# A change to a kernel

A Trainium2 kernel in raw Bass. Each change is traced through the code before it is run; then its result is given, and at the end why.

## The kernel

This version passes the check below. Parts that the changes do not touch are left out, as marked.

~~~python
# ... lines 1 to 4 stand in the diff
F32 = mybir.dt.float32
BF16 = mybir.dt.bfloat16
ALU = mybir.AluOpType
ACT = mybir.ActivationFunctionType
AX_X = mybir.AxisListType.X
AX_XY = mybir.AxisListType.XY
P = 128
NB = 4
T = 512
NT = T // P
H = 16
HD = P // H
GH = 4
NG = H // GH
PARTS = 3
STACK = HD * PARTS * PARTS
ALIBI = 2 * PARTS
# ... lines 22 to 26 left out
FLT_MAX = 3.0e38
# ... lines 28 to 35 left out
LAYERS = [
    dict(phase=L1_ATTN, kv=H, scale=P ** -0.5, causal=False, rope=None, alibi=False),
    dict(phase=L2_ATTN, kv=H, scale=HD ** -0.5, causal=True, rope=0, alibi=False),
    dict(phase=L2_GQA, kv=NG, scale=HD ** -0.5, causal=True, rope=1, alibi=False),
    dict(phase=L3_ATTN, kv=NG, scale=1.0, causal=True, rope=None, alibi=True),
]
PREP_USES = [5 if c["rope"] is not None else 3 for c in LAYERS]
PREP_BASE = [sum(NB * n for n in PREP_USES[:i]) for i in range(4)]
# ... lines 44 to 46 left out
ST_ITEMS = [_CAUSAL if c["causal"] else _WHOLE for c in LAYERS]
S_ITEMS = [[(NT - 1 - t, js) for t, js in _CAUSAL] if c["causal"] else _WHOLE for c in LAYERS]
NI = [len(x) for x in S_ITEMS]
ITEM_BASE = [sum(NB * NG * n for n in NI[:i]) for i in range(4)]
S_ORDER = [[0, 1, 5] * 5 + [1] if n == 16 else ([0, 1, 5] * 4)[:n] for n in NI]
def s_back(L, i):
    order = S_ORDER[L] + S_ORDER[L][:i]
# ... lines 54 to 59 stand in the diff
    chain = next(c for c in CHAINS if L in c)
    at = chain.index(L)
    before = chain[at - 1] if at else None
    after = chain[at + 1] if at + 1 < len(chain) else None
    is_first, is_last = isinstance(b, int) and b == 0, isinstance(b, int) and b == NB - 1
    last_block = None if is_first and before is None else (before, NB - 1) if is_first else (L, b - 1)
    next_block = None if is_last and after is None else (after, 0) if is_last else (L, b + 1)
    prev = (L, b, g - 1) if g else last_block and (*last_block, NG - 1)
    follow = (L, b, g + 1) if g < NG - 1 else next_block and (*next_block, 0)
    ahead = (L, b, g + 2) if g < 2 else next_block and (*next_block, g - 2)
    return prev, follow, ahead, next_block if g == 0 else None, last_block
# ... lines 71 to 74 left out
FEEDS = {0: L1_MOE, 2: L2_MOE}
# ... lines 76 to 78 left out
def score_passes(L, b, g, i):
    ahead = neighbours(L, b, g)[2]
    if L and is_first(b) and g == 0 and any(L == c[0] for c in CHAINS):
        todo = [((L, 0, 1), k) for k in range(FIRST_S, NI[L])] + [(ahead, k) for k in range(NI[L])]
        twice = len(todo) - NI[L]
        return todo[2 * i:2 * i + 2] if i < twice else todo[twice + i:twice + i + 1]
    return [(ahead, i)] if ahead and i < NI[ahead[0]] else []
# ... lines 86 to 93 left out
EARLIER = dict(norm=(2, 1), stats2=(2, 1), norm2=(2, 3), xt=(2, 6), out=(2, 7))
# ... lines 95 to 107 left out
FFN_BANKS = [(0, 1, 5, 2)] + [(0, 1, 2, 3)] * (NB - 1)
TERNARY_ABS_AT, TERNARY_SUM_AT, TERNARY_AT, SLOPES_AT = (2, 0), (2, 1), (2, 8), (3, 12)
ROUTE = {
    0: dict(logits={(2, 1, 6): 0, (2, 3, 8): 1, (3, 2, 9): 2}, maxes={(2, 1, 8): 0, (2, 3, 9): 1, (3, 2, 10): 2},
# ... lines 112 to 118 left out
            scatter={(2, 2): [(0, 0, 4)], (2, 3): [(0, 4, 8)], (3, 0): [(1, 0, 4)], (3, 1): [(1, 4, 8)], (3, 3): [(2, 0, 8)]}),
    2: dict(logits={(2, 1, 6): 0, (2, 3, 8): 1, (3, 2, 9): 2}, maxes={}, exp={},
# ... lines 121 to 125 left out
            scatter={(2, 2): [(0, 0, 3)], (2, 3): [(0, 3, 6)], (3, 0): [(0, 6, 8), (1, 0, 2)], (3, 1): [(1, 2, 8)], (3, 3): [(2, 0, 8)]}),
# ... lines 127 to 135 left out
SUM_TILE = {L1_MOE: {38: (0, 0), 39: (0, 1), 50: (1, 0), 51: (1, 1)}, L2_MOE: {31: (0, 0), 32: (0, 1), 44: (1, 0), 45: (1, 1)}}
# ... lines 137 to 142 left out
GATHER_FIRST = {L1_MOE: (4, 8), L2_MOE: (2, 5)}
LEFT_S = {1: list(range(6, 11)), 3: list(range(11))}
SECOND_STATS_ITEM, SECOND_NORM_ITEM, SECOND_XT_ITEM = {3: {0: 0, 1: 1}}, {3: 5}, {3: 9}
START_ROUTED_SUM, START_ROUTED_STATS = {(1, 2): (2, 0), (1, 3): (2, 1), (3, 1): (3, 0), (3, 2): (3, 1)}, {(1, 4): 0, (1, 5): 1, (3, 3): 0, (3, 4): 1}
START_ROUTED_NORM, START_ROUTED_XT, START_ROUTED_OUT = {(1, 9): 2, (3, 8): 3}, {(2, 2): 2, (3, 9): 3}, {(2, 3): 2, (3, 10): 3}
UP_BANKS = (0, 1, 3)
GROUPS, GROUP_BLOCKS = 2, 2
# ... lines 150 to 164 left out
QUAD = [q for p in ROUTED for q in quads_of(p)]
ROUTED_NO = [sum(x[1] is not None for x in QUAD[:q]) for q in range(len(QUAD) + 1)]
# ... lines 167 to 170 left out
def is_routed(q):
    return QUAD[q][1] is not None
def group_no(q):
    return ROUTED.index(QUAD[q][0]) * GROUPS + QUAD[q][1]
def part_no(p, b):
    return ROUTED.index(p) * NB + b
# ... lines 177 to 187 left out
def rows_landed(rq):
    counts = [x[3] for x in QUAD if x[1] is not None]
# ... lines 190 to 199 left out
for _n, _w in [("decay", 1), ("first", 1), ("mix", 1), ("ln1_w", 1), ("ln2_w", 1), ("bq", 1), ("bk", 1),
# ... lines 201 to 220 left out
def end_at(L, b):
    return EARLIER if is_last(b) and any(L == c[-1] for c in CHAINS) else LATER
def at_least(eng, sem, count):
    if isinstance(count, int) and count <= 0:
        return
    eng.wait_ge(sem, count)
def build(nc, d):
    ctx = ExitStack()
    with ctx:
        def sb(name, shape, dt=F32):
            return ctx.enter_context(nc.sbuf_tensor(name, shape, dt))
        def sem(name):
            return ctx.enter_context(nc.semaphore(name))
        bank = [ctx.enter_context(nc.psum_tensor(f"bank{i}", [P, T], F32)) for i in range(8)]
# ... lines 235 to 238 left out
        XT = sb("XT", [P, NB * T])
        XTS = sb("XTS", [P, T])
        WC = sb("WC", [P, W_TOTAL])
        CC = sb("CC", [P, C_TOTAL])
        RC = sb("RC", [P, R_TOTAL])
        ident = sb("ident", [P, P])
# ... lines 245 to 250 stand in the diff
        picked = picked_buf[:, :].rearrange("p (t k e) -> p t k e", k=2, e=E)
        WSEL, BSEL = picked_buf[:, 0:P], picked_buf[:, P:2 * P]
        tables = sb("tables", [P, 2, 2, T])
        MW = sb("MW", [P, max(E * SLAB[L2_MOE], NGATE * SLAB[L1_MOE])])
        MW1 = MW[:, 0:16 * P]
        hidden_bias = sb("hidden_bias", [NGATE * BIAS_ROWS, BIAS_COLS])
# ... lines 257 to 275 left out
        PT = [sb(f"PT{i}", [P, GH, T]) for i in range(2)]
        M = [sb(f"M{i}", [P, NT * GH]) for i in range(2)]
        MR = sb("MR", [P, NT * GH])
        MS = [sb(f"MS{i}", [P, NT, PARTS, GH], BF16) for i in range(2)]
# ... lines 280 to 330 left out
        XST = [PT[0][:, i, :] for i in range(2)]
        AS = [PT[0][:, 2 + i // 2, i % 2 * HID2:(i % 2 + 1) * HID2] for i in range(3)]
        strips = PT[0][:, 2:4, :].rearrange("p a b -> p (a b)")
        GATED_HALF = [strips[:, i * HIDDEN[L1_MOE]:(i + 1) * HIDDEN[L1_MOE]] for i in range(5)]
        HH = [PT[1][:, i // 2, i % 2 * HID2:(i % 2 + 1) * HID2] for i in range(4)]
        HT = [PT[1][:, 2 + i, :] for i in range(2)]
        XM0, XM, KM, KE = (PT[0][:, i, :] for i in range(4))
        SG, KV, RWKV, KF1 = (PT[1][:, i, :] for i in range(4))
# ... lines 339 to 348 left out
        HG = [PT[0][:, :, :], MW1.rearrange("p (a b) -> p a b", a=NT)]
        HT2 = PT[1]
# ... lines 351 to 361 left out
        ld_c, ld_w0 = sem("load_first"), sem("load_l0_weights")
        ld_x, ld_0, ld_w, ld_1, ld_t, ld_m1, ld_m2, ld_f = (sem("load_" + n) for n in
                                                            ("x", "l0", "weights", "l1", "tables", "moe1", "moe2", "ffn"))
        pool_const = sem("pool_const")
        pool_passed, pe_passed, dve_passed = sem("pool_passed"), sem("pe_passed"), sem("dve_passed")
        y_ready, y_added, var_ready, rstd_ready, normed, x_saved, xt_ready, xt_evac, out_done = (sem(n) for n in (
            "pe_y", "dve_y_added", "dve_var", "pool_rstd", "dve_normed", "pool_x_saved", "pe_xt", "act_xt", "dma_out"))
        z_sem, z2_sem, sel_ready, xm0_ready, xm_ready, kvr_ready, km_ready, ke_ready, rwkv_ready = (sem(n) for n in (
            "act_z", "dve_z", "dve_sel", "pool_xm0", "dve_xm", "pe_kvr", "dve_km", "act_ke", "dve_rwkv"))
        c0a, c0b, sg_ready = sem("act_cols0"), sem("dve_cols0"), sem("act_sigmoid")
        kv_ready, kf_ready, wkv_ready, gated, pick_ready = (sem(n) for n in ("dve_kv", "pool_kf", "dve_wkv", "pool_gated", "dve_pick"))
        (late_xm, late_k, late_km, late_ke, late_r, late_sg, late_v, late_kv, late_scan, late_den, late_num, late_inv, late_rwkv,
         late_y, late_added, late_var, late_rstd, late_n, late_xt_ready, late_xt, late_x) = (sem(n) for n in (
             "pool_late_xm", "pe_late_k", "dve_late_km", "act_late_ke", "pe_late_r", "act_late_tanh", "pe_late_v", "dve_late_kv",
             "dve_late_scan", "pool_late_den", "pool_late_num", "dve_late_inv", "pool_late_rwkv", "pe_late_y", "dve_late_added",
             "dve_late_var", "pool_late_rstd", "act_late_n", "pe_late_xt", "act_late_xt", "pool_late_x"))
        (proj_ready, prep_evac, parts_ready, parts_stored, v_placed, s_ready, max_done, m_split, mt_ready, m_evac,
         st_ready, exp_done, pv_done, o_evac, ot_ready, o_normed, ao_ready, ao_evac, xts_ready, alibi_rows) = (sem(n) for n in (
             "pe_proj", "prep_evac", "pool_parts", "dma_parts", "pool_v", "pe_scores", "dve_max", "dve_shift",
             "pe_shift", "act_shift", "pe_scores_t", "act_exp", "pe_pv", "act_o", "pe_o_t", "dve_o", "pe_ao", "act_ao",
# ... lines 382 to 387 stand in the diff
        lg_ready, gm_ready, ge_ready = sem("pe_logits"), sem("dve_gmax"), sem("act_gexp")
        ld_b, hidden_split, zx_ready = sem("load_hidden_bias"), sem("pool_hidden_bias"), sem("dve_shared")
        zeroed = sem("dma_zeroed")
        (picks_ready, rank_ready, slots_ready, tiles_ready, gidx_ready) = (sem(n) for n in (
            "dve_picks", "pe_rank", "dve_slots", "dve_tiles", "dve_gather_idx"))
        scattered = [sem(f"dma_scattered{i}") for i in range(GROUPS)]
        xs_landed = [sem(f"dma_xs{i}") for i in range(2)]
        ys_stored = [sem(f"dma_ys{i}") for i in range(2)]
        gathered = [sem(f"dma_gathered{i}") for i in range(2)]
        (xs_t, xst_ready, up_ready, half_ready, hh_ready, ht_ready, hte_ready, down_done, ys_ready) = (sem(n) for n in (
            "pe_xs_t", "act_xst", "pe_slot_up", "slot_half_hidden", "slot_hidden", "pe_slot_ht", "act_slot_ht", "pe_slot_down", "act_ys"))
        bias_split = sem("pool_up_bias")
        (qs_ready, qm_ready, fu_ready, fg_ready, fv_ready, fr_ready, fn_ready, ft_ready, ft_evac) = (sem(n) for n in (
# ... lines 401 to 407 left out
        def cc(name, i=0, rows=P):
# ... lines 409 to 424 left out
        def prep_uses(L):
            return ["q", "qs", "k", "ks", "v"] if LAYERS[L]["rope"] is not None else ["q", "k", "v"]
        def U(L, b, g):
            return (b + NB * L) * NG + g
        def half(L, b, g):
            return (b + NB * L) * 2 + g // 2
        def item(L, b, g, i=0):
            return (b * NG + g) * NI[L] + (ITEM_BASE[L] + i)
        def sequence(L, unit):
            for b in range(NB):
                for g in range(NG):
# ... lines 436 to 441 left out
        def prep_bank(L, b, what):
            if isinstance(b, int) and b == 0 and starts_chain(L):
                return bank[3 + "qkv".index(what)] if L == 0 else bank[7]
# ... lines 445 to 453 left out
        def q_from(L, t):
            return t * P if LAYERS[L]["causal"] else 0
        def k_to(L, t):
            return (t + 1) * P if LAYERS[L]["causal"] else T
        def masked_by_reduce(L, t):
            return LAYERS[L]["causal"] and k_to(L, t) > T // 2
        def v_slot(L, g, j):
            return g * GH + (0 if LAYERS[L]["kv"] == NG else j)
        def v_at(g):
            return (HD + 1) * (g % 2)
        def kv_slot(L, g, j):
            return g if LAYERS[L]["kv"] == NG else g * GH + j
        @block.sync
        def _(sp):
# ... lines 468 to 485 left out
            def later_loads(n):
                if n == 0:
                    sp.wait_ge(pool_const, 2)
                if n < 8:
                    for a in range(4 * (n % 4), 4 * (n % 4) + 4):
                        sp.dma_start(slots_x[n // 4].rearrange("(p a r) c -> p a (r c)", p=P, r=NT)[:, a, :], zeros).then_inc(zeroed, 16)
                    sp.dma_start(tables[:, n // 4, n // 2 % 2, n % 2 * (T // 2):(n % 2 + 1) * (T // 2)],
                                 d["tables"][n // 4, n // 2 % 2, :, n % 2 * (T // 2):(n % 2 + 1) * (T // 2)]).then_inc(ld_t, 16)
                    if n == 0:
                        sp.dma_start(slope[:, :], d["slopes"]).then_inc(ld_f, 16)
                    if n == 1:
# ... lines 497 to 502 stand in the diff
                    sp.wait_ge(ld_m1, LD_M1)
                    for e in range(NGATE):
                        sp.dma_start(MW[i:i + 1, e * SLAB[L1_MOE] + BIAS_AT:(e + 1) * SLAB[L1_MOE]].bitcast(BF16).rearrange("o (a b) -> o a b", b=BIAS_COLS),
                                     bias_split3[e * BIAS_ROWS:(e + 1) * BIAS_ROWS, i, :]).then_inc(ld_m1, 16)
                elif n - 8 < 3:
                    for e in range(3 * (n - 8), 3 * (n - 8) + 3):
                        at = slice(e * SLAB[L1_MOE], (e + 1) * SLAB[L1_MOE])
                        sp.dma_start(MW[:, at], d["m1_w"][:, at]).then_inc(ld_m1, 16)
            def store_parts(L, b):
                B = b + NB * L
                nk = LAYERS[L]["kv"] * HD
                for g in range(NG):
# ... lines 515 to 524 left out
            def load_stack(L, b, g):
                if not (L == 0 and isinstance(b, int) and b == 0):
                    if isinstance(b, int) and b == 0:
                        sp.wait_ge(st_ready, item(L - 1, NB - 1, g, NI[L - 1]))
                    else:
                        sp.wait_ge(st_ready, item(L, b - 1, g, NI[L]))
# ... lines 531 to 542 left out
            def routed_sp(p):
                for q, (layer, group, at, n) in enumerate(QUAD):
                    if layer != p or not is_routed(q):
                        continue
                    rq = ROUTED_NO[q]
                    if at == 0:
                        sp.wait_ge(tiles_ready, group_no(q) + 1)
                        sp.wait_ge(scattered[group], 16 * 2 * GROUP_TILES * (ROUTED.index(p) + 1))
# ... lines 551 to 554 left out
            def attention_sp(L):
                if LAYERS[L]["alibi"]:
# ... lines 557 to 562 left out
                    sp.dma_start(KS[STACK:STACK + ALIBI, 0:NG, :], d["kpos"]).then_inc(alibi_rows, 16)
# ... lines 564 to 568 left out
                def unit(L, b, g):
                    prev, follow, ahead, prep, end = neighbours(L, b, g)
                    if g == 0:
                        load_stack(L, b, 3)
                    if follow:
                        load_shift(*follow)
                    if prep:
                        store_parts(*prep)
                        load_stack(*prep, 0)
                    elif g >= 2 and ahead:
                        load_stack(ahead[0], ahead[1], g - 1)
                    if L == 0:
                        later_loads(b * NG + g)
# ... lines 582 to 595 left out
        def _(pool):
            g = nc.gpsimd
            def wait(sem, count):
                at_least(pool, sem, count)
# ... lines 600 to 605 left out
            g.iota(rev[:, :], pattern=[[-1, E]], base=E, channel_multiplier=0, allow_small_or_imprecise_dtypes=True)
            g.iota(chan_w[:, :], pattern=[[0, 1]], base=E * P, channel_multiplier=1, allow_small_or_imprecise_dtypes=True)
            g.memset(zeros, 0.0)
            g.iota(expert_no[:, :], pattern=[[1, E]], base=0, channel_multiplier=0, allow_small_or_imprecise_dtypes=True)
            g.iota(region[:, :], pattern=[[REGION, E]], base=0, channel_multiplier=0, allow_small_or_imprecise_dtypes=True)
            g.iota(slot_no[:, :], pattern=[[1, SLOT_TILES]], base=0, channel_multiplier=0, allow_small_or_imprecise_dtypes=True)
            g.memset(ones_bf[:, :], 1.0)
            g.memset(ones[:, :], 1.0).then_inc(pool_const, 1)
            def shifted(b):
# ... lines 615 to 618 left out
                g.tensor_tensor(XM0, xs, cols0[:, 0:1].to_broadcast([P, T]), ALU.mult).then_inc(xm0_ready, 1)
# ... lines 620 to 625 left out
            for gg in range(NG):
# ... lines 627 to 631 left out
            def post_root(p, b):
                n0 = norm_index(p, b)
                rstd(n0)
                if p == L2_GQA:
                    g.tensor_copy(blk(X1, b), YB[:, :, :].rearrange("p a b -> p (a b)")).then_inc(x_saved, 1)
            def post_save(p, b):
                pi = post_index(p, b)
                n0 = norm_index(p, b)
                if p in (L2_GQA, LAST):
                    return
                wait(normed, pi + 1) if len(NORMS[p]) == 1 else wait(var_ready, n0 + 2)
                if p in NEXT_BIAS:
                    if p == L0_MIX:
                        wait(sel_ready, 32)
                    bias = NEXT_BIAS[p]()
                    g.tensor_tensor(tiles(blk(X, b)), N1[:, :, :], bias.rearrange("p (a b) -> p a b", a=1).to_broadcast([P, NT, P]),
                                    ALU.add).then_inc(x_saved, 1)
                else:
                    g.tensor_copy(blk(X, b), N1[:, :, :].rearrange("p a b -> p (a b)")).then_inc(x_saved, 1)
                if len(NORMS[p]) == 2:
                    rstd(n0 + 1)
            def post(p, b):
                post_root(p, b)
                post_save(p, b)
# ... lines 656 to 672 left out
            def layer0_pool():
# ... lines 674 to 679 left out
                post_root(L0_MIX, 0)
                bonus(1)
                post_save(L0_MIX, 0)
# ... lines 683 to 685 left out
                prep_pool(0, 0, lambda: post_root(L0_MIX, 1))
                post_save(L0_MIX, 1)
                gate(2)
                post(L0_LINEAR, 1)
            def late_mix():
                b = NB - 1
                g.tensor_tensor(LXM, XTP[:, b, 1:T + 1], cc("mix").to_broadcast([P, T]), ALU.mult)
                g.tensor_tensor(LKV, XTP[:, b, 0:T], cols0[:, 0:1].to_broadcast([P, T]), ALU.mult)
# ... lines 694 to 724 left out
            def late_save(n, k):
                pool.wait_ge(late_n, 2 * n + k + 1)
                bias = rc("b_out") if k else BSEL
                g.tensor_tensor(tiles(blk(X, PRO + n)), N2[:, :, :], bias.rearrange("p (a b) -> p a b", a=1).to_broadcast([P, NT, P]),
                                ALU.add).then_inc(late_x, 1)
            def prep_pool(L, b, between=None):
                B = b + NB * L
                c = LAYERS[L]
                rope = c["rope"] is not None
                base = b * PREP_USES[L] + PREP_BASE[L]
                nk = c["kv"] * HD
                for i, (f, parts, n) in enumerate(((QF, PQ, P), (KF, PK, nk))):
                    x = "qk"[i]
                    if rope:
                        wait(prep_evac, base + 2 * i + 2)
                        g.tensor_tensor(f[0:n, :], RA[0:n, i, :], RB[0:n, i, :], ALU.add).then_inc(rotated, 1)
                        pool.drain()
                    else:
                        wait(prep_evac, base + i + 1)
                    wait(cast_done, B * 4 + 1 + CASTS[rope].index(x + "0" if rope else x))
# ... lines 745 to 747 left out
                    wait(cast_done, B * 4 + 1 + CASTS[rope].index(x + "1"))
                    pool.drain()
                    g.tensor_tensor(parts[0:n, 2, :], RA[0:n, i, :], parts[0:n, 1, :], ALU.subtract).then_inc(parts_ready, 1)
            def place_v(L, b, gg):
                c = LAYERS[L]
                n = GH if c["kv"] == H else 1
                wait(prep_evac, (b + 1) * PREP_USES[L] + PREP_BASE[L])
                wait(pv_done, (U(L, b, gg) - 3) * NT)
                g.tensor_copy(VA[:, :, gg * GH:gg * GH + n, v_at(gg):v_at(gg) + HD],
                              VST[:, :, gg * n * HD:(gg + 1) * n * HD].rearrange("p t (h e) -> p t h e", e=HD)
                              ).then_inc(v_placed, 1)
            def shift(L, b, gg):
                m = M[gg % 2][:, :].rearrange("p (t j) -> p t j", j=GH)
                r = MR[:, :].rearrange("p (t j) -> p t j", j=GH)
                to = MS[gg % 2]
                wait(max_done, item(L, b, gg, NI[L]))
                wait(mt_ready, U(L, b, gg) - 1)
                g.tensor_copy(to[:, :, 0, :], m)
                pool.drain()
                g.tensor_tensor(r, m, to[:, :, 0, :], ALU.subtract)
                pool.drain()
# ... lines 769 to 774 stand in the diff
                for gg in range(3):
                    place_v(L, 0, gg)
            def attention_pool(L):
                p = LAYERS[L]["phase"]
                if starts_chain(L):
# ... lines 780 to 786 stand in the diff
                    if prep:
                        prep_pool(*prep)
                    if L == 0 and b == 2 and gg == 0:
                        split_hidden_bias()
                    if L == 0 and (b, gg) == (0, 1):
                        late_save(0, 0)
# ... lines 793 to 799 left out
                    if p - 1 in ROUTED and is_first(b) and gg in (1, 3):
                        post_root(p - 1, 2 + gg // 2)
                    if p - 1 in ROUTED and is_first(b) and gg == 2:
                        post_save(p - 1, 2)
                    if gg == 1 and end:
                        post_root(LAYERS[end[0]]["phase"], end[1])
                    if gg == 2 and end:
                        post_save(LAYERS[end[0]]["phase"], end[1])
                    if gg == 2 and ahead:
                        place_v(ahead[0], ahead[1], 0)
                        place_v(ahead[0], ahead[1], 1)
                    if gg == 3 and ahead:
                        place_v(ahead[0], ahead[1], 2)
# ... lines 813 to 823 left out
                    if ahead:
                        shift(*ahead)
                    if L in ROUTE:
                        for part, first, end in ROUTE[L]["scatter"].get((b, gg), ()):
                            scatter(FEEDS[L], part, range(first, end))
                    if p - 1 in ROUTED and is_first(b) and gg == 1:
                        gather(p - 1, 3)
                    if p - 1 in ROUTED and is_first(b) and gg == 3:
                        post_save(p - 1, 3)
# ... lines 833 to 860 left out
            def scatter(p, b, some=range(2 * NT)):
                group = b // GROUP_BLOCKS
                before = LAYERS[BEFORE[p]]["phase"]
                rows = XG if p == L2_MOE else tiles(X[:, :], NB * NT)
                pool.wait_ge(slots_ready, part_no(p, b) + 1)
                pool.wait_ge(zeroed, 16 * 16 * GROUPS)
                if p == L1_MOE:
                    pool.wait_ge(x_saved, post_index(before, b) + 1)
                for n in some:
                    at, k = b * NT + n // 2, n % 2
                    g.indirect_dma_start(slots_x[group], bass.IndirectOffsetOnAxis(ap=IDXS[:, at, k:k + 1], axis=0),
                                         rows[:, at, :], None).then_inc(scattered[group], 16)
            def gather(p, b, some=range(2 * NT)):
                group = b // GROUP_BLOCKS
                no = ROUTED.index(p) * GROUPS + group
# ... lines 876 to 886 left out
            def routed_pool(p):
                post_root(LAYERS[BEFORE[p]]["phase"], NB - 1)
                post_save(LAYERS[BEFORE[p]]["phase"], NB - 1)
                scatter(p, 3)
                if p == L1_MOE:
                    split_up_bias()
                first, then = GATHER_FIRST[p]
                gather(p, 0)
                gather(p, 1, range(first))
                post_root(p, 0)
                gather(p, 1, range(first, then))
# ... lines 898 to 900 left out
                post_save(p, 0)
                for gg in range(3):
                    place_v(AFTER[p], 0, gg)
                post_root(p, 1)
                post_save(p, 1)
                shift(AFTER[p], 0, 0)
# ... lines 907 to 919 left out
            post_root(L3_ATTN, NB - 1)
            post_save(L3_ATTN, NB - 1)
            ffn_root(1)
            for b in range(2, NB):
                post_root(LAST, b - 2)
# ... lines 925 to 928 left out
        def _(act):
# ... lines 930 to 947 left out
            a.activation(cols0[:, 3:4], cc("first"), ACT.Exp).then_inc(c0a, 1)
# ... lines 949 to 972 left out
            def prep_act(L, b, what):
                c = LAYERS[L]
                B = b + NB * L
                base = b * PREP_USES[L] + PREP_BASE[L]
# ... lines 977 to 982 left out
                if what == "xts":
                    act.wait_ge(xt_evac, post_index(c["phase"] - 1, b) + 1)
                    at_least(act, proj_ready, base)
                    a.activation(XTS[:, :], blk(XT, b), ACT.Copy).then_inc(xts_ready, 1)
                elif what == "v":
                    if c["alibi"]:
                        return
                    act.wait_ge(proj_ready, base + PREP_USES[L])
                    at_least(act, v_placed, B * NG)
                    a.activation(VST[:, :, 0:nk], tiles(prep_bank(L, b, "v")[:, :])[:, :, 0:nk], ACT.Copy).then_inc(prep_evac, 1)
                elif what in ("q", "k"):
                    act.wait_ge(proj_ready, base + i + 1)
# ... lines 995 to 1022 left out
            def attention_act(L):
# ... lines 1024 to 1030 left out
                def unit(L, b, g):
                    u = U(L, b, g)
                    prev, follow, ahead, prep, end = neighbours(L, b, g)
                    for i, (kt, js) in enumerate(ST_ITEMS[L]):
                        q0 = q_from(L, kt)
                        w = T - q0
                        act.wait_ge(st_ready, item(L, b, g, i) + 1)
                        at_least(act, pv_done, u * NT + kt - 1)
                        a.activation(PT[kt % 2][:, js[0]:js[-1] + 1, q0:T],
                                     tiles(bank[st_bank(L, g, i)][:, 0:w * len(js)], len(js)), ACT.Exp,
                                     scale=c["scale"]).then_inc(exp_done, 1)
# ... lines 1042 to 1183 left out
        def _(dve):
# ... lines 1185 to 1208 left out
            def post_sum(p, b, ks=(0, 1)):
# ... lines 1210 to 1212 left out
                elif p in ROUTED:
                    dve.wait_ge(gathered[b % 2], 16 * 2 * NT * (ROUTED.index(p) * GROUPS + b // 2 + 1))
# ... lines 1215 to 1332 left out
            def late_dve(n, what):
# ... lines 1334 to 1336 left out
                if what == "scan_k":
                    dve.wait_ge(late_ke, 1)
                    v.tensor_tensor_scan(SA[:, 1, 1:T + 1], cols0[:, 2:3].to_broadcast([P, T]), LKE, 0.0, ALU.mult, ALU.add).then_inc(late_scan, 1)
# ... lines 1340 to 1343 left out
                if what == "scan_kv":
                    v.tensor_tensor_scan(SA[:, 0, 1:T + 1], cols0[:, 2:3].to_broadcast([P, T]), LKV, 0.0, ALU.mult, ALU.add).then_inc(late_scan, 1)
# ... lines 1346 to 1366 left out
            def prep_dve(L, b, i):
                c = LAYERS[L]
                B = b + NB * L
                base = b * PREP_USES[L] + PREP_BASE[L]
                what = prep_uses(L)[i]
                nk = c["kv"] * HD
                if what == "v":
                    if c["alibi"]:
                        dve.wait_ge(proj_ready, base + i + 1)
                        at_least(dve, v_placed, B * NG)
                        v.tensor_tensor(VST[:, :, 0:nk], tiles(prep_bank(L, b, "v")[:, :])[:, :, 0:nk],
                                        rc("bv").rearrange("p (a b) -> p a b", a=1).to_broadcast([P, NT, nk]), ALU.add).then_inc(prep_evac, 1)
                elif c["rope"] is not None:
# ... lines 1380 to 1382 left out
                    dve.wait_ge(proj_ready, base + i + 1)
# ... lines 1384 to 1386 left out
            def reduce(L, b, g, i, early=False):
# ... lines 1388 to 1390 left out
                dve.wait_ge(s_ready, item(L, b, g, i) + 1)
# ... lines 1392 to 1413 left out
            def attention_dve(L):
# ... lines 1415 to 1428 left out
                def unit(L, b, g):
                    u = U(L, b, g)
                    prev, follow, ahead, prep, end = neighbours(L, b, g)
                    for i in range(NI[L]):
                        for unit_ahead, k in score_passes(L, b, g, i):
                            reduce(*unit_ahead, k)
                        if p - 1 in ROUTED and is_first(b):
                            if (g, i) in START_ROUTED_SUM:
                                part, k = START_ROUTED_SUM[g, i]
# ... lines 1438 to 1446 left out
                        if L in ROUTE:
# ... lines 1448 to 1450 left out
                            if (b, g, i) in at["picks"]:
                                part, step = at["picks"][b, g, i]
                                picks(FEEDS[L], part, [step])
                            if (b, g, i) in at["slots"]:
                                part, step = at["slots"][b, g, i]
# ... lines 1456 to 1493 left out
            def picks(p, b, steps):
                t = gate_tiles(b)
                first = p == L1_MOE
# ... lines 1497 to 1543 left out
            def slots(p, b, steps):
                first = b % GROUP_BLOCKS * NT
# ... lines 1546 to 1604 left out
            def routed_dve(p):
# ... lines 1606 to 1620 left out
                for k in PAIRS_OF[p]:
                    for j in range(PAIR_TILES[k]):
# ... lines 1623 to 1656 left out
                        if r in SUM_TILE[p]:
                            part, piece = SUM_TILE[p][r]
# ... lines 1659 to 1699 left out
            def slopes():
# ... lines 1701 to 1710 left out
                v.tensor_copy(slope_w[:, :, :], slope_p[:, :].rearrange("p (a b) -> p a b", b=1).to_broadcast([H, PARTS, T])).then_inc(slope_ready, 1)
# ... lines 1712 to 1754 left out
        def _(pe):
# ... lines 1756 to 1851 left out
            def prep_pe(L, b, i):
                c = LAYERS[L]
                B = b + NB * L
                base = b * PREP_USES[L] + PREP_BASE[L]
                what = prep_uses(L)[i]
                if prep_bank(L, b, what) in bank[6:]:
                    at_least(pe, prep_evac, base + i)
                if i == 0:
                    if prep_bank(L, b, what) is bank[7]:
                        pe.wait_ge(xt_evac, post_index(c["phase"] - 1, 0) + 1)
                    elif c["phase"] - 1 in ROUTED and b == 1:
                        pe.wait_ge(xt_evac, post_index(c["phase"] - 1, 1) + 1)
# ... lines 1864 to 1872 left out
                    else:
                        pe.wait_ge(xt_evac, post_index(c["phase"], b) - 2)
                w = attn_weights(L)[("q", "qs", "k", "ks", "v").index(what)]
# ... lines 1876 to 1887 left out
            def score(L, b, g, i, early=False):
                t, js = S_ITEMS[L][i]
                to = bank[7 - i % 2 * 2] if early else bank[S_ORDER[L][i]]
                causal = LAYERS[L]["causal"]
# ... lines 1892 to 1896 left out
                if not early:
                    at_least(pe, max_done, item(L, b, g, i) + 1 - s_back(L, i))
                elif i > 1:
                    pe.wait_ge(max_done, item(L, b, g, i) - 1)
                elif i:
                    pe.wait_ge(xst_ready, (ROUTED.index(LAYERS[L]["phase"] - 1) + 1) * GROUPS * GROUP_QUADS)
                else:
                    pe.wait_ge(prep_evac, PREP_BASE[L] + PREP_USES[L])
                for n, j in enumerate(js):
                    s = to[:, n * kl:(n + 1) * kl]
                    by_pe = causal and not masked_by_reduce(L, t)
                    r = mm(s, QS[0:ROWS_SHIFT, g * GH + j, t * P:(t + 1) * P], KS[0:ROWS_SHIFT, kv_slot(L, g, j), 0:kl],
                           start=True, stop=not by_pe)
                    if by_pe:
                        r = mm(s[:, kl - P:kl], identb[:, :], maskb[:, :], start=False, stop=True)
# ... lines 1912 to 1918 stand in the diff
                at_least(pe, exp_done, item(L, b, g, i) - 1)
                for n, j in enumerate(js):
                    s = bank[st_bank(L, g, i)][:, n * w:(n + 1) * w]
                    r = mm(s, KS[:, kv_slot(L, g, j), kt * P:(kt + 1) * P], QS[:, g * GH + j, T - w:T], start=True, stop=not causal)
                    if causal:
                        r = mm(s[:, 0:P], maskb[:, :], identb[:, :], start=False, stop=True)
                r.then_inc(st_ready, 1)
            def values(L, b, g, kt):
                u = U(L, b, g)
                q0 = q_from(L, kt)
                if kt == 0:
# ... lines 1930 to 1936 stand in the diff
                r.then_inc(pv_done, 1)
            def shift_t(L, b, g):
                w = U(L, b, g)
                pe.wait_ge(m_split, w + 1)
                at_least(pe, o_normed, (b + NB * L) * 2 + (g - 2) // 2 + 1)
                to = bank[7][0:PARTS * GH, 0:T // 2].bitcast(BF16)
                for t in range(NT):
                    r = tr(to[:, t * P:(t + 1) * P], MS[g % 2][:, t, :, :].rearrange("p a b -> p (a b)"), identb[:, :])
# ... lines 1945 to 1953 left out
            def ao_t(L, b, preps):
                pe.wait_ge(o_normed, half(L, b, NG - 1) + 2)
                at_least(pe, prep_evac, preps)
                if L in FEEDS and b == 2:
                    pe.wait_ge(slots_ready, part_no(FEEDS[L], 1) + 1)
# ... lines 1959 to 1961 left out
            def ffn_up_tile(b, i):
                to = bank[FFN_BANKS[b][i]]
                mm(to[:, :], blk(XT, b)[:, i * P:(i + 1) * P], FW1[:, :], start=True, stop=False)
                mm(to[:, :], pick_parts[:, :], up_bias[:, :], start=False, stop=True).then_inc(fu_ready, 1)
            def attention_pe(L):
                c = LAYERS[L]
                p = c["phase"]
                if starts_chain(L):
# ... lines 1970 to 1974 left out
                    for i in LEFT_S.get(L, ()):
                        score(L, 0, 0, i, True)
                        if i == SECOND_XT_ITEM.get(L):
# ... lines 1978 to 1984 left out
                    for g in range(0 if L else 2):
                        for i in range(NI[L]):
# ... lines 1987 to 1990 left out
                def unit(L, b, g):
                    u = U(L, b, g)
                    prev, follow, ahead, prep, end = neighbours(L, b, g)
                    for i in range(NI[L]):
# ... lines 1995 to 1997 left out
                        if prep:
                            at = PE_PREP[LAYERS[prep[0]]["rope"] is not None]
                            if i in at:
                                prep_pe(*prep, at[i])
                        if prev and i == 1:
                            values(*prev, NT - 1)
                        for kt in range(NT - 1):
                            if i == min(kt_end(L, kt) + 1, NI[L] - 1):
                                values(L, b, g, kt)
                        if follow and i == shift_at(L, b, g):
                            if L == 0:
                                late_freed(b, g)
                            shift_t(*follow)
# ... lines 2011 to 2013 left out
                        if prev and prev[2] % 2 and i == O_T_AT:
                            o_t(*prev, u + 2 if follow else u + 1, not follow)
                        if L == 0 and (b, g, i) in LATE_PE:
                            late_pe(*LATE_PE[b, g, i])
                        if end and g == 0 and i == AO_T_AT:
                            ao_t(*end, PREP_BASE[prep[0]] + (prep[1] + 1) * PREP_USES[prep[0]] if prep else PREP_BASE[L] + NB * PREP_USES[L])
                        if end and (g, i) == Y_AT:
                            pe.wait_ge(ao_evac, end[1] + NB * end[0] + 1)
                            y_out(AOT, attn_weights(end[0])[5], end[1], LAYERS[end[0]]["phase"])
                        if end and (g, i) == end_at(L, b)["xt"]:
                            if L in FEEDS and b > 1:
                                pe.wait_ge(slots_ready, part_no(FEEDS[L], b - 2) + 1)
                            xt(LAYERS[end[0]]["phase"], end[1], bank[6])
                        if L == 3 and is_last(b) and (g, i) == TERNARY_SUM_AT:
                            pe.wait_ge(qs_ready, 1)
                            pe.wait_ge(max_done, ITEM_BASE[L] + NB * NG * NI[L])
# ... lines 2030 to 2036 left out
                        if L in ROUTE:
                            at = ROUTE[L]
                            if (b, g, i) in at["logits"]:
                                if at["logits"][b, g, i] == 0:
                                    pe.wait_ge(y_added, post_index(p, 1) + 1)
                                logits(FEEDS[L], at["logits"][b, g, i])
                            if (b, g, i) in at["rank"]:
                                rank(FEEDS[L], at["rank"][b, g, i])
                sequence(L, unit)
                if ends_chain(L):
                    values(L, NB - 1, NG - 1, NT - 1)
                    o_t(L, NB - 1, NG - 1, U(L, NB - 1, NG - 1) + 1, True)
            def last_ao(L):
                ao_t(L, NB - 1, NB * PREP_USES[L] + PREP_BASE[L])
            def last_y(L):
                pe.wait_ge(ao_evac, NB * L + NB)
                y_out(AOT, attn_weights(L)[5], NB - 1, LAYERS[L]["phase"])
            def scored(L):
                pe.wait_ge(exp_done, ITEM_BASE[L] + NB * NG * NI[L])
                pe.wait_ge(max_done, ITEM_BASE[L] + NB * NG * NI[L])
# ... lines 2057 to 2062 left out
            def rank(p, b):
                group, first = b // GROUP_BLOCKS, b % GROUP_BLOCKS * NT
                end = first + NT
                to = bank[6]
                pe.wait_ge(picks_ready, part_no(p, b) + 1)
                chosen = GA[:, group * GROUP_TILES:(group + 1) * GROUP_TILES, :]
                mm(to[:, first * E:end * E], before_tri[:, :], chosen[:, first:end, :].rearrange("p a b -> p (a b)"),
                   start=True, stop=False, skip_group_check=True)
                for t in range(end):
                    at, stop = max(first, t + 1), end + int(end == GROUP_TILES)
                    if stop > at:
                        r = mm(to[:, at * E:stop * E].rearrange("p (a b) -> p a b", b=E), ones_bf[:, :],
                               chosen[:, t:t + 1, :].to_broadcast([P, stop - at, E]), start=False, stop=True, skip_group_check=True)
# ... lines 2076 to 2081 left out
            def routed_pe(p):
# ... lines 2083 to 2098 left out
                def up(n):
                    q, i = tile_of(n)
                    _, group, first, _ = QUAD[q]
                    to = bank[UP_BANKS[n % 3]]
                    if group is None:
# ... lines 2104 to 2106 left out
                        if i == 0:
                            pe.wait_ge(xt_evac, post_index(p - 1, first) + 1)
# ... lines 2109 to 2118 left out
                    if p == L1_MOE:
                        at_least(pe, half_ready, n - 2)
                        mm(to[:, 0:2 * h], rows, w, start=True, stop=False)
                        mm(to[:, 0:2 * h], ones_bf[:, :], bias, start=False, stop=True).then_inc(up_ready, 1)
                    else:
                        at_least(pe, hh_ready, n - 2)
                        mm(to[:, 0:2 * h], rows, w, start=True, stop=True).then_inc(up_ready, 1)
# ... lines 2126 to 2149 left out
                for k in PAIRS_OF[p]:
                    if run_at(k) == 0:
                        slots_t(k // 2)
                    for j in range(PAIR_TILES[k]):
# ... lines 2154 to 2160 left out
                        if r == LAST_XT_TILE[p]:
                            xt(LAYERS[L]["phase"], NB - 1, bank[7])
# ... lines 2163 to 2170 left out
                        for i in FIRST_S_TILE[p].get(r, ()):
# ... lines 2172 to 2227 left out
def _rotary(interleaved):
    freqs = np.float32(1.0) / np.float32(10000.0) ** (np.arange(0, HD, 2, dtype=np.float32) / np.float32(HD))
    angle = np.arange(T, dtype=np.float32)[None, :] * freqs[:, None].astype(np.float32)
    ch = np.arange(P) % HD
    f = ch // 2 if interleaved else ch % (HD // 2)
    sign = np.where((ch % 2 == 0) if interleaved else (ch < HD // 2), -1.0, 1.0).astype(np.float32)
    return np.stack([np.cos(angle)[f], np.sin(angle)[f] * sign[:, None]]).astype(np.float32)
def _swap(n, interleaved):
    ch = np.arange(n)
    return ch ^ 1 if interleaved else ch ^ (HD // 2)
def kernel(**inputs):
    import ml_dtypes
    import concourse.bacc as bacc
    from concourse.bass_utils import run_bass_kernel_spmd
    a = {k: np.asarray(x) for k, x in inputs.items()}
    c = np.ascontiguousarray
    bf = ml_dtypes.bfloat16
    arrays = {}
    x = a["L0_attn_x"]
    arrays["L0_attn_x"] = c(x)
    arrays["xT"] = c(x.reshape(NB * T, P).T)
# ... lines 2249 to 2257 left out
    arrays["wpack"] = c(np.concatenate([w[n] for n in W_COLS], axis=1))
    def col(v):
        out = np.zeros((-(-v.size // P) * P,), np.float32)
        out[:v.size] = v.reshape(-1)
        return out.reshape(-1, P).T
    cols = {"decay": a["L0_attn_time_decay"], "first": a["L0_attn_time_first"], "mix": a["L0_attn_time_mix"],
# ... lines 2264 to 2266 left out
    arrays["cols"] = c(np.concatenate([col(cols[n]) for n in C_COLS], axis=1))
    rows = {"logits": a["L0_ffn_logits"], "u": a["L0_ffn_u"], "gate_b": a["L1_ffn_gate_b"],
            "b_out": a["L1_attn_b_out"], "bv": a["L3_attn_bv"], "bo": a["L3_attn_bo"], "f_b1": a["L3_ffn_b1"], "f_b2": a["L3_ffn_b2"]}
    arrays["rows"] = c(np.concatenate([rows[n].reshape(-1) for n in R_COLS]))
    arrays["L0_ffn_W"] = c(a["L0_ffn_W"].reshape(E * P, P))
    arrays["L0_ffn_b"] = c(a["L0_ffn_b"])
    for n, k in (("l1_wq", "L1_attn_Wq"), ("l1_wk", "L1_attn_Wk"), ("l1_wv", "L1_attn_Wv")):
        arrays[n] = c(a[k].T)
# ... lines 2275 to 2280 stand in the diff
    def experts(name):
        return np.concatenate([a["L1_ffn_" + name], a["L1_ffn_s" + name][None]])
    low = np.zeros((NGATE, P, P), np.float32)
    low[:, :f1 - P] = experts("w2")[:, P:]
    low[:, f1 - P] = experts("b2")
    room = np.zeros((P, f1), np.float32)
    arrays["m1_w"] = c(np.concatenate([np.concatenate([experts("w1")[e], experts("w3")[e], experts("w2")[e, :P], low[e], room], axis=1)
                                       for e in range(NGATE)], axis=1))
    arrays["m1_b"] = c(np.concatenate([experts("b1"), experts("b3")], axis=1).reshape(NGATE * BIAS_ROWS, BIAS_COLS))
    w13 = a["L2_ffn_w13"]
    f2 = w13.shape[1] // 2
    slabs = [np.concatenate([w13[e].T, *a["L2_ffn_w2"][e].T.reshape(f2 // P, P, P)], axis=1) for e in range(E)]
    arrays["m2_w"] = c(np.concatenate(slabs, axis=1))
    arrays["f_w1"] = c(a["L3_ffn_w1"].T)
    arrays["f_w2"] = c(a["L3_ffn_w2"].T.reshape(4, P, P).transpose(1, 0, 2))
    arrays["slopes"] = c(a["L3_attn_slopes"].reshape(H, 1))
    pad = np.zeros((P - STACK, H, T))
    arrays["qpad"] = pad.astype(bf)
    pad[ROWS_SHIFT - STACK:] = 1.0
    arrays["kpad"] = pad.astype(bf)
    pos = np.arange(T)
    kp = np.stack([pos // 256 * 256, pos % 256]).astype(bf)
    arrays["kpos"] = c(np.broadcast_to(np.tile(kp, (PARTS, 1))[:, None, :], (ALIBI, NG, T)))
    nc = bacc.Bacc("TRN2", target_bir_lowering=False, num_devices=1, dynamic_dma_scratch_size=4096)
    d = {n: nc.dram_tensor("in_" + n, v.shape, mybir.dt.from_np(v.dtype), kind="ExternalInput").ap() for n, v in arrays.items()}
    d["out"] = nc.dram_tensor("out_x", (NB, T, P), F32, kind="ExternalOutput").ap()
    build(nc, d)
    r = run_bass_kernel_spmd(nc, [{"in_" + n: v for n, v in arrays.items()}], core_ids=[0])
    return r.results[0]["out_x"]
~~~

## The check

Each version is built for the chip and then run in the instruction-level simulator with its race detector on. The run must end, and the outputs must be finite and agree with the reference within bounds. A version can fail by a data race, a semaphore race, a deadlock, NaN or inf, wrong values, a read of memory that it has not written, or a refusal by the build. The simulator fills memory that was never written with NaN and refuses most reads of bytes that still belong to an earlier tile.

## Change 1, to the kernel above

~~~diff
--- before.py
+++ after.py
@@ -1,4 +1,5 @@
 from contextlib import ExitStack
+from itertools import islice
 import numpy as np
 import concourse.bass as bass
 from concourse import mybir
@@ -54,6 +55,12 @@
     return NI[L] + i - max(k for k in range(len(order)) if order[k] == S_ORDER[L][i])
 def st_bank(L, g, i):
     return 2 + (g * NI[L] + i) % 2
+DIAGONAL_AT = {1: (0, 0, 2), 3: (0, 2, 4), 5: (1, 0, 2), 7: (1, 2, 4), 8: (2, 0, 2), 9: (2, 2, 4), 10: (3, 0, 4)}
+DIAGONALS = [2, 4, 6, 7]
+CUT_BY_PE = [(2, 3, 1), (2, 3, 3)]
+def cut_by_pool(L, b, g):
+    return LAYERS[L]["causal"] and g > 0 and not (b == 0 and L in (1, 3)) and (L, b, g) not in CUT_BY_PE
+CUT_UNITS = [(L, b, g) for L in range(4) for b in range(NB) for g in range(NG) if cut_by_pool(L, b, g)]
 def kt_end(L, kt):
     return max(i for i, (t, _) in enumerate(ST_ITEMS[L]) if t == kt) + 1
 def neighbours(L, b, g):
@@ -245,6 +252,7 @@
         identb = sb("identb", [P, P], BF16)
         maskw = sb("maskw", [P, T], BF16)
         maskb = maskw[:, T - P:T]
+        keep = sb("keep", [P, P])
         masked_scores = {k: sb(f"masked_scores{k}", [P, T], BF16) for k in (0, 1, 5)}
         WQKV1 = sb("WQKV1", [P, 3, P])
         picked_buf = sb("picked", [P, 2 * P])
@@ -382,6 +390,7 @@
              "pool_xts", "dma_alibi"))
         qm_used, tern_ready = sem("dve_absum_used"), sem("dve_ternary")
         slope_ready = sem("dve_slope")
+        ld_keep, cut_done = sem("load_keep"), sem("pool_cut")
         rotated, rest_ready, cast_done = sem("pool_rotated"), sem("pool_rest"), sem("act_cast")
         stack_landed = [sem(f"dma_stack{g}") for g in range(NG)]
         shift_landed = [sem(f"dma_shift{i}") for i in range(2)]
@@ -497,6 +506,8 @@
                         sp.dma_start(FW1[:, :], d["f_w1"]).then_inc(ld_f, 16)
                     if n == 2:
                         sp.dma_start(FW2[:, :, :], d["f_w2"]).then_inc(ld_f, 16)
+                    if n == 3:
+                        sp.dma_start(keep[:, :], d["keep"]).then_inc(ld_keep, 16)
                 elif 12 <= n < 12 + PARTS:
                     i = n - 12
                     sp.wait_ge(hidden_split, 1)
@@ -769,6 +780,12 @@
                 g.tensor_copy(to[:, :, 1, :], r)
                 pool.drain()
                 g.tensor_tensor(to[:, :, 2, :], r, to[:, :, 1, :], ALU.subtract).then_inc(m_split, 1)
+            def cut(L, b, gg, i):
+                kt, first, end = DIAGONAL_AT[i]
+                p = PT[kt % 2][:, first:end, kt * P:(kt + 1) * P]
+                pool.wait_ge(exp_done, item(L, b, gg, i) + 1)
+                g.tensor_tensor(p, p, keep[:, :].rearrange("p (a b) -> p a b", a=1).to_broadcast([P, end - first, P]),
+                                ALU.min).then_inc(cut_done, 1)
             def start_pool(L):
                 if L:
                     prep_pool(L, 0)
@@ -780,7 +797,34 @@
                     if L == 0:
                         shift(L, 0, 0)
                     shift(L, 0, 1)
+                def cut_unit(L, b, gg):
+                    prev, follow, ahead, prep, end = neighbours(L, b, gg)
+                    save_at = 2 if end_at(L, b) is EARLIER else 10
+                    pieces = iter([(FEEDS[L], part, n) for part, first, to in ROUTE[L]["scatter"].get((b, gg), ()) for n in range(first, to)]
+                                  if L in ROUTE else [])
+                    for i in range(NI[L]):
+                        if i in DIAGONAL_AT:
+                            cut(L, b, gg, i)
+                        if gg == 2 and ahead and i == 0:
+                            place_v(ahead[0], ahead[1], 0)
+                            place_v(ahead[0], ahead[1], 1)
+                        if gg == 3 and ahead and i == 4:
+                            place_v(ahead[0], ahead[1], 2)
+                        if gg == 1 and end and i == 10:
+                            post_root(LAYERS[end[0]]["phase"], end[1])
+                        if gg == 2 and end and i == save_at:
+                            post_save(LAYERS[end[0]]["phase"], end[1])
+                        if i in (2, 4, 6):
+                            for layer, part, n in islice(pieces, 1):
+                                scatter(layer, part, [n])
+                    if ahead:
+                        shift(*ahead)
                 def unit(L, b, gg):
+                    if cut_by_pool(L, b, gg):
+                        if (L, b, gg) == CUT_UNITS[0]:
+                            pool.wait_ge(ld_keep, 16)
+                        cut_unit(L, b, gg)
+                        return
                     prev, follow, ahead, prep, end = neighbours(L, b, gg)
                     if gg == 0:
                         place_v(L, b, 3)
@@ -1912,7 +1956,7 @@
                 r.then_inc(s_ready, 1)
             def score_t(L, b, g, i):
                 kt, js = ST_ITEMS[L][i]
-                causal = LAYERS[L]["causal"]
+                causal = LAYERS[L]["causal"] and not cut_by_pool(L, b, g)
                 w = T - q_from(L, kt)
                 if i == 0:
                     pe.wait_ge(shift_landed[g % 2], (half(L, b, g) + 1) * 48)
@@ -1930,7 +1974,10 @@
                     if g % 2 == 0:
                         at_least(pe, o_evac, half(L, b, g))
                     pe.wait_ge(v_placed, u + 1)
-                pe.wait_ge(exp_done, item(L, b, g, kt_end(L, kt)))
+                if cut_by_pool(L, b, g):
+                    pe.wait_ge(cut_done, CUT_UNITS.index((L, b, g)) * DIAGONALS[-1] + DIAGONALS[kt])
+                else:
+                    pe.wait_ge(exp_done, item(L, b, g, kt_end(L, kt)))
                 for j in range(GH):
                     r = mm(bank[4][32 * j:32 * (j + 1), q0:T], VA[:, kt, v_slot(L, g, j), :], PT[kt % 2][:, j, q0:T],
                            start=(kt == 0 and g % 2 == 0), stop=(kt == NT - 1 and g % 2 == 1), skip_group_check=True)
@@ -2275,6 +2322,7 @@
     arrays["ident"] = np.eye(P, dtype=np.float32)
     arrays["identb"] = np.eye(P).astype(bf)
     triangle = np.where(np.arange(P)[None, :] > np.arange(P)[:, None], MASKED, 0.0)
+    arrays["keep"] = np.where(np.arange(P)[None, :] >= np.arange(P)[:, None], np.float32(FLT_MAX), np.float32(0.0)).astype(np.float32)
     arrays["maskw"] = np.concatenate([np.zeros((P, T - P)), triangle], axis=1).astype(bf)
     arrays["tables"] = c(np.stack([_rotary(True), _rotary(False)]))
     f1 = a["L1_ffn_w1"].shape[2]
~~~

### Trace

1. The diff in order.
 - `islice` is imported.
 - `DIAGONAL_AT`, `DIAGONALS`, `CUT_BY_PE`, `cut_by_pool` and `CUT_UNITS` are added.
 - SBUF tensor `keep` [128,128] fp32 is added, 512 bytes a partition.
 - Semaphores `ld_keep` and `cut_done` are added.
 - The load of `keep` is issued from SP at `n == 3`.
 - Pool `cut` takes an in-place min on slices of `PT`.
 - Pool `cut_unit` replaces the body of `unit` for cut units.
 - `score_t` drops the mask matmul in those units.
 - `values` waits on `cut_done` instead of `exp_done`.
 - The host array `keep` is added.

2. Item numbering. `_CAUSAL` is not printed, but `LEFT_S[3] = range(11)` and the bank width fix it. A bank holds 512 fp32. kt=0 (w=512) takes one head an item, items 0-3. kt=1 (w=384) takes items 4-7. kt=2 (w=256) takes two heads, items 8-9. kt=3 (w=128) takes item 10. `DIAGONAL_AT` puts heads 0-1 of kt=0 at item 1 and heads 2-3 at item 3, kt=1 at 5 and 7, kt=2 at 8 and 9, kt=3 at 10. The cumulative counts are 2, 4, 6, 7, equal to `DIAGONALS`.

3. Is the mask oriented correctly? The old matmul `mm(s[:, 0:P], maskb, identb)` gives triangle.T, so key row k is masked where k > q. `keep` is 3e38 where column q >= row k and 0 elsewhere. The same entries become 0. The diagonal block sits at PT columns `kt*P:(kt+1)*P`, because item output starts at q0 = kt*P. The values match.

4. Does an unmasked future score harm? Exp may reach inf, most readily with alibi in layer 3. min(inf, 0) is 0, and PE reads only after the cut. Scores are finite, so no NaN arises from exp. The maxima still come from `score`, whose mask is untouched, so kept entries are unchanged. Inf can exist only briefly in `PT`.

5. Is `cut` ordered after ACT? `cut(...,3)` waits `exp_done >= item + 4`, which covers heads 2-3, and the earlier cut covers heads 0-1. ACT writes other heads meanwhile, so the byte ranges are disjoint. PE for kt=0 waits base+2, whose last cut waited for exp item 3, the same count `kt_end` gave (4). For kt=1, 2 and 3 the last cuts are at 7, 9 and 10, against `kt_end` 8, 10 and 11. No exp coverage is lost.

6. WAR on `PT`. ACT for kt=2 writes `PT[0]` after `pv_done >= u*NT + 1`, meaning values kt=0 done, which followed both cuts of kt=0. The next unit's kt=0 waits u*NT-1, the previous unit's kt=2 values. That also follows its cuts. Closed.

7. `cut_done` totals. Each cut unit issues 7 increments. `CUT_UNITS` runs L, then b, then g, the order of `sequence`. The first unit is (1,1,1): L=0 is not causal and (1,0,*) is excluded. Its base is 0. The next, (1,1,2), has base 7, and PE wants 9 for kt=0. Only Pool increments the semaphore, in order. (2,3,1) and (2,3,3) are absent from the list and keep the mask matmul and `exp_done`, so the numbering stays matched.

8. `keep` landing: one DMA, its own semaphore, full 16, awaited by Pool before its first cut at (1,1,1). SP issues it at n=3 in layer 0. Pool is the only reader. The operands are SBUF fp32; the Trainium skill's GPSIMD page bars only PSUM operands, and none is here. In this elementwise op each core handles its own 16 partitions, so the neighbouring Pool instructions here cause no cross-core stale read.

9. PSUM group in `score_t`: `stop=not causal` becomes True for the single matmul, `r` is that matmul, and `st_ready` still increments once. The wait `exp_done item-1` that frees the bank remains.

10. Can Pool block before a cut that PE needs? PE runs values kt=0 at i=5, kt=1 at 9, kt=2 at 10, and kt=3 at i=1 of the next unit. At gg=2, i=0, Pool's `place_v(ahead,1)` needs `(U-3)*NT` = all values of unit g=1, the last of which PE issues at unit 2, i=1. That needs unit 1's seventh cut, already issued, so PE passes. At gg=3, i=4, `place_v(...,2)` needs unit 2's last values, issued at i=1 of unit 3. These also guard `VA`, since the wait covers the block's previous user of the slot.

11. `post_root` at gg=1, i=10 comes after cut 10. DVE's early norm is at (2,1), and DVE held there stalls PE only at i=5 of unit 2, so Pool can get there. `post_save` at i=2 for the EARLIER layout precedes norm2 at (2,3). DVE at (2,3) then waits for a Pool step that needs only exp item 1 and earlier variance. Had it sat at 10, DVE would stall PE; it does not. The LATER table is left out, so whether norm2 falls after i=10 there cannot be shown.

12. Scatter pieces. `islice(pieces,1)` at i = 2, 4, 6 issues at most three. For L=2, (2,2) has range 0-3 = 3 and (2,3) has 3-6 = 3. (3,0) is g=0 and uses the old path. (3,1) with 6 and (3,3) with 8 are exactly `CUT_BY_PE`. L=0 is not causal. No piece is lost. Scattering at (2,2,2) waits `slots_ready` part 0. PE stalls at (2,2,5) if DVE's slot step for part 0 comes later than about item 5. The logits are at (2,1,6), but the slots table is not printed. PE demands part 0 before its xt in block 2 and part 1 before `ao_t` in (3,0), so the slots follow soon after the logits. No cycle is shown.

13. `shift(*ahead)` ends a cut unit wherever `ahead` exists and awaits maxima produced at this unit's last items. PE does not need it until `shift_t(follow)` a unit later. Skipped branches: the printed ones for gg=0, L=0 or the first block after a routed phase do not apply to cut units. Lines 793-799 and 813-823 are not printed, so nothing can be concluded about them.

14. Space: 512 bytes more per partition is small growth, and the total cannot be formed.

15. Weighing. The riskiest new access is the in-place min on `PT` between ACT's exp and PE's values, closed by `pool.wait_ge(exp_done, ...)` before and `pe.wait_ge(cut_done, ...)` after. The residual risk is a cycle through Pool's in-order waits at (2,2) or in the LATER layout. The printed lines show none, so the forecast is a pass.

Verdict before the run: it passes the check (chance of passing: 71 in 100).

### Result

The version was refused by the build.

~~~text
AssertionError: tensor_tensor on nc.gpsimd: min with in0 dt.float32, in1 dt.float32 and out dt.float32 has no Pool-engine datapath: with a floating-point out the Pool engine runs only pow, or add, subtract and mult on floating-point inputs (neuron-cc: NCC_IBIR766 "the Pool engine only supports pow/add/subtract/mult for float TensorTensor", or NCC_IXCG966 / NCC_IXCG083 when in0 is a 32- or 64-bit integer); use nc.vector.tensor_tensor
  line 445, in sequence: unit(L, b, g)
  line 826, in unit: cut_unit(L, b, gg)
  line 807, in cut_unit: cut(L, b, gg, i)
  line 787, in cut: g.tensor_tensor(p, p, keep[:, :].rearrange("p (a b) -> p a b", a=1).to_broadcast([P, end - first, P]),
~~~

## Trying a fix

The message refuses `g.tensor_tensor` with `ALU.min` on three fp32 operands: with a floating-point output Pool runs only pow, add, subtract and mult. `cut`, added by the change, asks for exactly that min, and the first cut unit reaches it through `cut_unit` while the kernel is built. A repair must still zero the entries where k > q before `values` reads them. A mult by 0 and 1 would not do, since an unmasked future score may reach inf in exp, and inf times 0 is NaN. The message names the Vector engine, which has the min. So `cut` moves there, into the item loop of `attention_dve`, with the same waits and increments. `cut_unit` only threaded Pool's own work around the cuts, so Pool returns to its ordinary `unit`. No other printed Pool line asks for min.

~~~diff
--- before.py
+++ after.py
@@ -391,5 +391,5 @@
         qm_used, tern_ready = sem("dve_absum_used"), sem("dve_ternary")
         slope_ready = sem("dve_slope")
-        ld_keep, cut_done = sem("load_keep"), sem("pool_cut")
+        ld_keep, cut_done = sem("load_keep"), sem("dve_cut")
         rotated, rest_ready, cast_done = sem("pool_rotated"), sem("pool_rest"), sem("act_cast")
         stack_landed = [sem(f"dma_stack{g}") for g in range(NG)]
@@ -781,10 +781,4 @@
                 pool.drain()
                 g.tensor_tensor(to[:, :, 2, :], r, to[:, :, 1, :], ALU.subtract).then_inc(m_split, 1)
-            def cut(L, b, gg, i):
-                kt, first, end = DIAGONAL_AT[i]
-                p = PT[kt % 2][:, first:end, kt * P:(kt + 1) * P]
-                pool.wait_ge(exp_done, item(L, b, gg, i) + 1)
-                g.tensor_tensor(p, p, keep[:, :].rearrange("p (a b) -> p a b", a=1).to_broadcast([P, end - first, P]),
-                                ALU.min).then_inc(cut_done, 1)
             def start_pool(L):
                 if L:
@@ -798,32 +792,5 @@
                         shift(L, 0, 0)
                     shift(L, 0, 1)
-                def cut_unit(L, b, gg):
-                    prev, follow, ahead, prep, end = neighbours(L, b, gg)
-                    save_at = 2 if end_at(L, b) is EARLIER else 10
-                    pieces = iter([(FEEDS[L], part, n) for part, first, to in ROUTE[L]["scatter"].get((b, gg), ()) for n in range(first, to)]
-                                  if L in ROUTE else [])
-                    for i in range(NI[L]):
-                        if i in DIAGONAL_AT:
-                            cut(L, b, gg, i)
-                        if gg == 2 and ahead and i == 0:
-                            place_v(ahead[0], ahead[1], 0)
-                            place_v(ahead[0], ahead[1], 1)
-                        if gg == 3 and ahead and i == 4:
-                            place_v(ahead[0], ahead[1], 2)
-                        if gg == 1 and end and i == 10:
-                            post_root(LAYERS[end[0]]["phase"], end[1])
-                        if gg == 2 and end and i == save_at:
-                            post_save(LAYERS[end[0]]["phase"], end[1])
-                        if i in (2, 4, 6):
-                            for layer, part, n in islice(pieces, 1):
-                                scatter(layer, part, [n])
-                    if ahead:
-                        shift(*ahead)
                 def unit(L, b, gg):
-                    if cut_by_pool(L, b, gg):
-                        if (L, b, gg) == CUT_UNITS[0]:
-                            pool.wait_ge(ld_keep, 16)
-                        cut_unit(L, b, gg)
-                        return
                     prev, follow, ahead, prep, end = neighbours(L, b, gg)
                     if gg == 0:
@@ -1429,4 +1396,12 @@
                     v.tensor_tensor((RB if sw else RA)[0:n, k, :], prep_bank(L, b, what)[0:n, :], tables[0:n, c["rope"], int(sw), :],
                                     ALU.mult).then_inc(prep_evac, 1)
+            def cut(L, b, g, i):
+                kt, first, end = DIAGONAL_AT[i]
+                block_p = PT[kt % 2][:, first:end, kt * P:(kt + 1) * P]
+                if (L, b, g) == CUT_UNITS[0] and i == 1:
+                    dve.wait_ge(ld_keep, 16)
+                dve.wait_ge(exp_done, item(L, b, g, i) + 1)
+                v.tensor_tensor(block_p, block_p, keep[:, :].rearrange("p (a b) -> p a b", a=1).to_broadcast([P, end - first, P]),
+                                ALU.min).then_inc(cut_done, 1)
             def reduce(L, b, g, i, early=False):
                 t, js = S_ITEMS[L][i]
@@ -1477,4 +1452,6 @@
                         for unit_ahead, k in score_passes(L, b, g, i):
                             reduce(*unit_ahead, k)
+                        if cut_by_pool(L, b, g) and i in DIAGONAL_AT:
+                            cut(L, b, g, i)
                         if p - 1 in ROUTED and is_first(b):
                             if (g, i) in START_ROUTED_SUM:
~~~

The Vector engine has the fp32 min, and both inputs start at partition 0. Each cut still follows its exp and precedes `values`; the seven increments a unit keep their order. Cut 3 precedes the values at item 5, cut 7 those at item 9, and cut 9 those at item 10. The new risk is a cycle: the Vector queue now waits for exp of the current item, and parts of the Vector and Scalar loops are left out. Restoring Pool's order removes another such risk, so a pass is likelier. Chance of passing: 73 in 100.

The patched version produced NaN or inf.

~~~text
NonfiniteError: dt.float32@bank3_set:[[512, 128], [1, 512]]_acted has 1209 nonfinite elements, 1.84478759765625%
~~~

### A second try, on top of the first

The first fault is gone: the build accepts the Vector min, and another fault that it hid now shows. The message names fp32 data of `bank3`, 128 by 512, "acted", with 1209 nonfinite elements, 1.84% of 65536. Bank 3 is one of the two that `st_bank` gives to transposed scores, and `ACT.Exp` reads it. The change's `causal` line in `score_t` left future scores unmasked, while the shift subtracts a maximum taken over allowed keys only, so exp overflows. A min after exp comes too late. Here the mask can act on the scores before exp. Clamping after exp, or cutting there by mult, leaves that inf. So the Vector engine now takes the min in PSUM, for all 11 items of a unit, between `st_ready` and exp, and `values` waits on `exp_done` again.

~~~diff
--- before.py
+++ after.py
@@ -56,6 +56,4 @@
 def st_bank(L, g, i):
     return 2 + (g * NI[L] + i) % 2
-DIAGONAL_AT = {1: (0, 0, 2), 3: (0, 2, 4), 5: (1, 0, 2), 7: (1, 2, 4), 8: (2, 0, 2), 9: (2, 2, 4), 10: (3, 0, 4)}
-DIAGONALS = [2, 4, 6, 7]
 CUT_BY_PE = [(2, 3, 1), (2, 3, 3)]
 def cut_by_pool(L, b, g):
@@ -1047,4 +1045,6 @@
                         w = T - q0
                         act.wait_ge(st_ready, item(L, b, g, i) + 1)
+                        if cut_by_pool(L, b, g):
+                            act.wait_ge(cut_done, CUT_UNITS.index((L, b, g)) * NI[L] + i + 1)
                         at_least(act, pv_done, u * NT + kt - 1)
                         a.activation(PT[kt % 2][:, js[0]:js[-1] + 1, q0:T],
@@ -1397,10 +1397,11 @@
                                     ALU.mult).then_inc(prep_evac, 1)
             def cut(L, b, g, i):
-                kt, first, end = DIAGONAL_AT[i]
-                block_p = PT[kt % 2][:, first:end, kt * P:(kt + 1) * P]
-                if (L, b, g) == CUT_UNITS[0] and i == 1:
+                kt, js = ST_ITEMS[L][i]
+                w = T - q_from(L, kt)
+                block_s = tiles(bank[st_bank(L, g, i)][:, 0:w * len(js)], len(js))[:, :, 0:P]
+                if (L, b, g) == CUT_UNITS[0] and i == 0:
                     dve.wait_ge(ld_keep, 16)
-                dve.wait_ge(exp_done, item(L, b, g, i) + 1)
-                v.tensor_tensor(block_p, block_p, keep[:, :].rearrange("p (a b) -> p a b", a=1).to_broadcast([P, end - first, P]),
+                dve.wait_ge(st_ready, item(L, b, g, i) + 1)
+                v.tensor_tensor(block_s, block_s, keep[:, :].rearrange("p (a b) -> p a b", a=1).to_broadcast([P, len(js), P]),
                                 ALU.min).then_inc(cut_done, 1)
             def reduce(L, b, g, i, early=False):
@@ -1452,5 +1453,5 @@
                         for unit_ahead, k in score_passes(L, b, g, i):
                             reduce(*unit_ahead, k)
-                        if cut_by_pool(L, b, g) and i in DIAGONAL_AT:
+                        if cut_by_pool(L, b, g):
                             cut(L, b, g, i)
                         if p - 1 in ROUTED and is_first(b):
@@ -1952,8 +1953,5 @@
                         at_least(pe, o_evac, half(L, b, g))
                     pe.wait_ge(v_placed, u + 1)
-                if cut_by_pool(L, b, g):
-                    pe.wait_ge(cut_done, CUT_UNITS.index((L, b, g)) * DIAGONALS[-1] + DIAGONALS[kt])
-                else:
-                    pe.wait_ge(exp_done, item(L, b, g, kt_end(L, kt)))
+                pe.wait_ge(exp_done, item(L, b, g, kt_end(L, kt)))
                 for j in range(GH):
                     r = mm(bank[4][32 * j:32 * (j + 1), q0:T], VA[:, kt, v_slot(L, g, j), :], PT[kt % 2][:, j, q0:T],
@@ -2300,5 +2298,5 @@
     arrays["identb"] = np.eye(P).astype(bf)
     triangle = np.where(np.arange(P)[None, :] > np.arange(P)[:, None], MASKED, 0.0)
-    arrays["keep"] = np.where(np.arange(P)[None, :] >= np.arange(P)[:, None], np.float32(FLT_MAX), np.float32(0.0)).astype(np.float32)
+    arrays["keep"] = np.where(np.arange(P)[None, :] >= np.arange(P)[:, None], np.float32(FLT_MAX), np.float32(MASKED)).astype(np.float32)
     arrays["maskw"] = np.concatenate([np.zeros((P, T - P)), triangle], axis=1).astype(bf)
     arrays["tables"] = c(np.stack([_rotary(True), _rotary(False)]))
~~~

Masked scores now enter exp at `MASKED`, likely a large negative constant, and come out as zero; allowed scores are untouched by the min with `FLT_MAX`. One of the two inputs is in PSUM. Each bank passes from PE to Vector to Scalar by semaphore, and PE reuses it after `exp_done`. Eleven increments a unit match `NI[L]`. The remaining risk is a cycle, as exp now waits on the Vector queue, whose steps are partly left out. Chance of passing: 78 in 100.

The patched version passed the check.

The run confirms that both refusals are gone and that no cycle arose; the patched version was not run on a chip. It cures both faults: future scores are masked before exp. It gives up the cut on Pool, and exp now waits on the Vector queue. That `MASKED` is large and negative was guessed. `CUT_BY_PE` could now likely be emptied, and the `islice` import is unused; no run tested either.

## Why change 1 failed

Two rules decide the case. The first, from the build's message, limits the fp32 `tensor_tensor` operations of Pool; before the change no printed Pool line went beyond them, and PE masked the transposed scores by matmul.

The second shows in the simulator's refusal after the first try: the results of an exp have to be finite where it runs, not only after a later min. The message names the bank and the count; that the unmasked future scores overflowed exp is read from the code, and the last run agrees with it. Before the change the mask matmul in `score_t` lowered the future scores before `ACT.Exp` read the bank.

On a chip. The build refuses this version, so no program exists and nothing reaches a chip.

The trace in hindsight. Step 8 went wrong. It checked `g.tensor_tensor(p, p, keep..., ALU.min)` for memory space and core mapping only, and took the lack of a bar on SBUF operands as permission for `ALU.min`; the operation was never examined against its dtype. A hint stood in the code: every printed Pool `tensor_tensor` outside the change uses `ALU.mult`, `ALU.add` or `ALU.subtract`, so `min` was new on that engine.

Step 4 saw that exp may reach inf, but dismissed it because the min would remove it before PE reads. The first try kept that reasoning and met the nonfinite refusal, so the same step held the second fault too.

Steps 2, 5, 6 and 7 recount correctly: 2, 4, 6 and 7 cuts, `kt_end` of 4, 8, 10 and 11, and seven increments a unit. Step 15 ranked the ordering on `PT` as the riskiest point, although legality is decided first. The patched version needs eleven increments a unit, since every item holds a diagonal block before exp.

To carry over. When a change adds a `tensor_tensor` on `nc.gpsimd`, check the ALU operation together with the operand dtypes, not only the memory: by the message, a floating-point output allows only pow, or add, subtract and mult on floating-point inputs. When it moves a mask past an exp, check that the unmasked values stay finite.
